# A change to a kernel

A Trainium2 kernel in Tile. Each change is traced through the code before it is run; then its result is given, and at the end why.

## The inputs

From the reference program:

~~~python
kernel_name = 'mk_xattn_ffn_d2_seqx_r4_1a9d7b'
~~~

The reference program's inputs, by name, type and shape:

~~~text
x: float32 [4, 512, 512]
ctx_1024: float32 [4, 512, 256]
L0_xattn_in_proj_w: float32 [512, 256]
L0_xattn_conv_w: float32 [512, 4]
L0_xattn_conv_b: float32 [512]
L0_xattn_x_proj_w: float32 [48, 512]
L0_xattn_dt_proj_w: float32 [512, 16]
L0_xattn_dt_proj_b: float32 [512]
L0_xattn_A_log: float32 [512, 16]
L0_xattn_D: float32 [512]
L0_ffn_gate_weight: float32 [64, 512]
L0_ffn_gate_up_proj: float32 [64, 384, 512]
L0_ffn_down_proj: float32 [64, 512, 192]
L0_ffn_similarity: float32 [64, 64]
L1_xattn_Wq: float32 [512, 2048]
L1_xattn_Wk: float32 [256, 2048]
L1_xattn_Wv: float32 [256, 2048]
L1_xattn_Wo: float32 [2048, 512]
L1_xattn_gq: float32 [128]
L1_xattn_gk: float32 [128]
L1_ffn_w1: float32 [2048, 512]
L1_ffn_w2: float32 [512, 2048]
~~~

## The kernel

This version passes the check below. Parts that the changes do not touch are left out, as marked.

~~~python
from contextlib import ExitStack
import concourse.bass as bass
import concourse.tile as tile
from concourse import mybir
from concourse._compat import with_exitstack
from concourse.masks import make_identity
F32 = mybir.dt.float32
F16 = mybir.dt.float16
BF16 = mybir.dt.bfloat16
I16 = mybir.dt.int16
I32 = mybir.dt.int32
U32 = mybir.dt.uint32
# ... lines 13 to 17 left out
P = 128
B, S, DM = 4, 512, 512
NT = B * S // P
NC = DM // P
CTX = 256
EPS = 1e-5
DS, DC, DR = 16, 4, 16
NG = 4
E, TOPK, SEL, FI = 64, 8, 4, 192
THRESH = 0.5
FL = FI - P
ROOMS = ((352, 2), (328, 4), (312, 8), (300, 12), (292, 16), (284, 24), (276, 30), (268, 36),
         (264, 40), (256, 46), (248, 54), (240, 58), (232, E))
THREE = 40
LESS = [(m - less, end) for (m, end), less in zip(ROOMS, [m for m, _ in ROOMS[1:]] + [0])]
ROOM = [next(m for m, end in ROOMS if i < end) for i in range(E)]
BASE = [2 * i + min(i, THREE) for i in range(E + 1)]
ROWS = [sum(ROOM[:i]) for i in range(E + 1)]
NB = BASE[E]
# ... lines 37 to 43 stand in the diff
class Common:
    def __init__(self, tc, pool):
        nc = tc.nc
        self.tc, self.nc, self.pool = tc, nc, pool
        self.ident = pool.tile([P, P], F32, name="ident")
        make_identity(nc, self.ident)
        self.ones = pool.tile([P, P], F32, name="ones")
        nc.vector.memset(self.ones, 1.0)
        self.half = pool.tile([P, 1], F32, name="mhalf")
        nc.vector.memset(self.half, -0.5)
    def gains(self, w):
        nc, pool = self.nc, self.pool
        g = pool.tile([HD, 2], F32, name="gains")
        nc.gpsimd.dma_start(g[:, 0:1], w["gq"])
        nc.gpsimd.dma_start(g[:, 1:2], w["gk"])
        self.gkq = pool.tile([HD, 1], F32, name="gkq")
        nc.gpsimd.tensor_tensor(self.gkq, g[:, 0:1], g[:, 1:2], ALU.mult)
        nc.gpsimd.tensor_scalar(self.gkq, self.gkq, HD ** -0.5, None, ALU.mult)
def rsqrt(nc, pool, out, v, tag):
    shape = list(out.shape)
    r = pool.tile(shape, F32, name=f"rs_r_{tag}", tag=f"rs_r_{tag}")
    t = pool.tile(shape, F32, name=f"rs_t_{tag}", tag=f"rs_t_{tag}")
    nc.scalar.activation(t, v, AF.Sqrt)
    nc.vector.reciprocal(r, t)
    nc.vector.tensor_tensor(t, r, r, ALU.mult)
    nc.vector.tensor_tensor(t, t, v, ALU.mult)
    nc.vector.tensor_scalar(t, t, -0.5, 1.5, ALU.mult, ALU.add)
    nc.vector.tensor_tensor(out, r, t, ALU.mult)
def layernorm_stats(nc, pool, xs, tag):
    n = len(xs)
    mv = pool.tile([P, n, 2], F32, name=f"mv_{tag}", tag=f"mv_{tag}")
    for i, x in enumerate(xs):
# ... lines 76 to 81 left out
    rsqrt(nc, pool, rstd, ve, tag)
    return mv, rstd
class Plan:
    def __init__(self):
        self.steps, self.count, self.now = [], 0, 0
    def at(self, time, f, *a):
        self.steps.append((time, self.count, f, a))
# ... lines 89 to 95 left out
class Stats:
    def __init__(self, cm, x_all, pool, work):
        self.cm, self.x_all, self.work = cm, x_all, work
        self.all = [pool.tile([P, 2, 4], F32, name=f"s_all{i}") for i in range(NT // 2)]
        self.rstd, self.nmr = ([t[:, :, k] for t in self.all] for k in (2, 3))
    def pair(self, i):
        nc = self.cm.nc
        mv, rstd, nmr = self.all[i], self.rstd[i], self.nmr[i]
        for t in range(2):
            st = self.work.tile([P, 6], F32, name="s_st")
            nc.vector.bn_stats(st, self.x_all[:, 2 * i + t, :])
# ... lines 107 to 112 left out
class Gate:
    W = E + SEL
    def __init__(self, cm, x_all, w, dr, const, work, rows, turned, psum, stats):
        self.cm, self.x_all, self.dr, self.stats = cm, x_all, dr, stats
# ... lines 117 to 120 left out
        self.four = const.tile([P, TOPK], F32, name="four")
        nc.vector.memset(self.four, 2.0)
        self.s = {}
    def norm(self, t):
        nc = self.nc
        n, i = divmod(t, 2)
        xn = self.s[t] = self.rows.tile([P, DM], F32, name="g_xn")
        nc.scalar.activation(xn, self.x_all[:, t, :], AF.Identity,
                             bias=self.stats.nmr[n][:, i:i + 1],
                             scale=self.stats.rstd[n][:, i:i + 1])
        nc.sync.dma_start(self.dr["xn"][t * P:(t + 1) * P, :], xn)
    def turn(self, t):
# ... lines 133 to 175 left out
def ssm_phase(ctx, cm, x_all, w, kv, router_stats):
    tc, nc = cm.tc, cm.nc
    pool = {n: ctx.enter_context(tc.tile_pool(name=f"a_p{n}", bufs=n)) for n in (1, 2, 3, 4, 5, 6)}
    cp = ctx.enter_context(tc.tile_pool(name="a_const", bufs=1))
    small = ctx.enter_context(tc.tile_pool(name="a_small", bufs=2))
    dp = ctx.enter_context(tc.tile_pool(name="a_dram", bufs=1, space=DRAM))
    ps = ctx.enter_context(tc.tile_pool(name="a_ps", bufs=1, space=PSUM))
    py = ctx.enter_context(tc.tile_pool(name="a_py", bufs=1, space=PSUM))
    pda = ctx.enter_context(tc.tile_pool(name="a_pda", bufs=2, space=PSUM))
    KC = CTX // P
    NP = DS // 2
# ... lines 187 to 217 left out
    for at, rows_ in ((slice(0, DR), slice(0, DR)), (slice(R // 2, R), slice(DR, DR + 2 * DS))):
# ... lines 219 to 252 left out
            nc.tensor.matmul(pin, winT[:, k, c * P:(c + 1) * P], s["ctx"][:, k, DC - 1:],
                             start=k == 0, stop=k == KC - 1)
    def take_conv_0(c):
# ... lines 256 to 261 left out
        nc.scalar.activation(u, pin, AF.Identity, bias=vecs["conv_b"][:, c:c + 1],
                             scale=vecs["conv_w"][:, c, DC - 1:])
# ... lines 264 to 274 left out
    def fold(c):
        t = wsc[c] = pool[3].tile([P, DC, CTX], F32, name="wsc", tag="dBu" if c < 3 else "hc")
        for j in range(DC):
            scale = vecs["conv_w"][:, c, j:j + 1]
# ... lines 279 to 315 left out
    def silu_gz(b):
        s = st[b]
        for c in range(NC):
            gz = pool[5].tile([P, S], F32, name="gz")
            nc.scalar.activation(gz, x_all[:, b * NC + c, :], AF.Silu, bias=s["nmr"][:, c:c + 1],
                                 scale=s["rstd"][:, c:c + 1])
# ... lines 322 to 332 left out
        for name, row in (("bb", g * NG), ("cb", DS + g * NG)):
# ... lines 334 to 373 left out
    def load_wv(n):
        g = n // (S // P) % (H // HG)
        cols = slice(g * HG * HD, (g + 1) * HG * HD)
# ... lines 377 to 381 left out
        at = slice(DC - 1 + kc * P, DC - 1 + (kc + 1) * P)
        for k in range(KC):
            nc.tensor.matmul(pv, st[b]["ctx"][:, k, at], Wv[:, k, :], start=k == 0,
                             stop=k == KC - 1)
# ... lines 386 to 399 left out
    def decays(q, early=False):
        if q < len(seq) and q not in dAs:
# ... lines 402 to 404 left out
            for j in range(2):
                n = 2 * i + j
                nc.scalar.activation(dAs[q][:, j, :], st[b]["delta"][c], AF.Exp,
                                     scale=negA[:, c, n:n + 1])
# ... lines 409 to 435 left out
    def direct(b, c):
        st[b]["Du"] = pool[1].tile([P, S], F32, name="Du")
        nc.scalar.activation(st[b]["Du"], st[b]["u"][c], AF.Copy, scale=vecs["D"][:, c:c + 1])
# ... lines 439 to 449 left out
        t = pool[1].tile([P, NC, P], F32, name="yg")
# ... lines 451 to 497 left out
    keys = Keys(cm, w, kv, cm.k_small, lambda n: pool[1].tile([P, S], F32, name=f"k_{n}",
                                                              tag={"sq": "e", "kT": "wt"}[n]),
                key_bank, lambda b: (st[b]["ctx"], DC - 1))
# ... lines 501 to 577 left out
    for q, (b, c, i) in enumerate(seq):
# ... lines 579 to 584 left out
        if i == 3:
            direct(b, c)
# ... lines 587 to 594 left out
        late = 6 if c == NC - 1 or q < NP else 1
        if i == late + 1:
# ... lines 597 to 599 left out
        if i == late:
# ... lines 601 to 629 left out
def moe_phase(ctx, cm, x_all, w, kv, dr, router_stats, out):
    tc, nc = cm.tc, cm.nc
    keep = ctx.enter_context(tc.tile_pool(name="b_keep", bufs=1))
    dp = ctx.enter_context(tc.tile_pool(name="b_dram", bufs=1, space=DRAM))
    y_dram = dp.tile([ROWS[E], DM], F32, name="y_dram")
    z_dram = dp.tile([NOV * P, DM], F32, name="z_dram")
    r = dict(wk=keep.tile([P, NT, TOPK], F32, name="wk"),
             pos=keep.tile([P, NT, TOPK], I32, name="pos"),
# ... lines 638 to 642 left out
    tern = Ternary(cm, keep, w)
    late = ctx.enter_context(tc.tile_pool(name="b_late", bufs=1))
    with ExitStack() as es:
        more = es.enter_context(tc.tile_pool(name="b_more", bufs=1))
        keys = Keys(cm, w, kv, cm.k_small, None, None, None)
        with tc.manual_schedule(), tc.tile_pool(name="e_w", bufs=4) as wp:
            ex = Experts(cm, w, dr, y_dram, r, wp)
            route(cm, x_all, w, dr, router_stats, r, more, late, keys, ex)
            ctx_k = ex.run(tern, more, late, keys, kv)
        many = nc.values_load(r["many"][0:1, 0:1], min_val=0, max_val=NOV)
# ... lines 653 to 659 stand in the diff
    for t in range(NT):
        for k in range(TOPK):
            combine_slot(cm, gp, x_all, y_dram, wk, pos, t, k)
def combine_slot(cm, pool, x_all, y_dram, wk, pos, t, k):
    nc = cm.nc
    yg = gather(nc, pool, "yg", DM, y_dram[:, :], pos[:, t, k:k + 1])
    nc.vector.scalar_tensor_tensor(x_all[:, t, :], yg, wk[:, t, k:k + 1], x_all[:, t, :],
                                   ALU.mult, ALU.add)
@with_exitstack
def route(ctx, cm, x_all, w, dr, router_stats, r, more, late, keys, ex):
    tc, nc = cm.tc, cm.nc
    cp = ctx.enter_context(tc.tile_pool(name="r_const", bufs=1))
    p2 = ctx.enter_context(tc.tile_pool(name="r_p2", bufs=2))
    p3 = ctx.enter_context(tc.tile_pool(name="r_p3", bufs=3))
    ps = ctx.enter_context(tc.tile_pool(name="r_ps", bufs=1, space=PSUM))
    pt2 = ctx.enter_context(tc.tile_pool(name="r_pt", bufs=2, space=PSUM))
# ... lines 676 to 678 left out
    LOW, SL = 11, TOPK
# ... lines 680 to 683 left out
    def iota(shape, name, pattern, mult=0, dtype=I32, long=False):
        t = late.tile(shape, dtype, name=name, tag="hq") if long else cp.tile(shape, dtype, name=name)
        gp.iota(t, pattern=pattern, base=0, channel_multiplier=mult)
        return t
    def cast(t, name, dtype=F32):
        f = c[name] = cp.tile(list(t.shape), dtype, name=name)
# ... lines 690 to 700 left out
    def made(name, shape, pattern, mult=0, dtype=F32):
# ... lines 702 to 715 left out
    router = Gate(cm, x_all, w, dr, cp, p2, p3, pt2, pl1, router_stats)
    nc.sync.dma_start(sim, w["similarity"])
    k_ctx = cp.tile([P, CTX // P, S], F32, name="k_ctx")
    heads = list(range(H // 2, H))
    banks = dict(pk="k", kpss="k")
    def load_keys():
        nc.sync.dma_start(k_ctx, w["ctxT"][:, S:2 * S].rearrange("(k p) s -> p k s", p=P))
        keys.load(H // 2, H, late, "hid")
    keys.row = lambda n: cp.tile([P, S], F32, name=f"k_{n}")
    keys.psum = lambda shape, name: pl1.tile(shape, F32, name=name, tag=banks[name])
    keys.ctx = lambda b: (k_ctx, 0)
    def some_key(pk="k", kpss="g_plT"):
        banks.update(pk=pk, kpss=kpss)
        keys.task(1, heads.pop(0))
    m48 = r["m48"] = more.tile([P, NT, 2, E], F16, name="m48")
    mT = late.tile([E, NT, P], F16, name="mT", tag="Th")
# ... lines 732 to 734 left out
    def count(t):
# ... lines 736 to 739 left out
        h, i = divmod(t, HALF)
# ... lines 741 to 807 left out
        at = slice(h * HALF, (h + 1) * HALF)
# ... lines 809 to 815 left out
        at = slice(h * HALF, (h + 1) * HALF)
        v = p2.tile([P, HALF, TOPK], I32, name="v")
        vec.tensor_scalar(v, top[:, at, :], -1.0, None, ALU.add)
        for out, op, by in ((col, ALU.arith_shift_right, 7), (lin, ALU.bitwise_and, P - 1)):
# ... lines 820 to 833 left out
        act.activation(ot, ol, AF.Copy, scale=c["tok"][:, t:t + 1])
        c["ot", t], c["ob", t] = ot, ob
    def tokens(t):
        if t == 0:
            c["list"] = pt2.tile([P, 3 * E], F32, name="plist", tag="pt")
# ... lines 839 to 853 left out
        ks = cp.tile([E, E], F32, name="keys")
# ... lines 855 to 858 left out
        c["at"] = cp.tile([E, E], F16, name="at")
        vec.tensor_scalar(c["at"], c["e"][0:E, :], place, None, ALU.is_equal)
# ... lines 861 to 866 left out
    def to_places():
# ... lines 868 to 874 left out
        pk = ps.tile([P, 3, E], F32, name="ptok", tag="big1")
# ... lines 876 to 884 left out
    made("bias", [1, HALF, E], [[0, HALF], [1 << LOW, E]], 0, BF16)
# ... lines 886 to 897 left out
    for t in range(2):
        ahead("norm", t)
        ahead("turn", t)
# ... lines 901 to 903 left out
    for t in range(0, NT, 2):
        ahead("turn", t + 2)
# ... lines 906 to 910 left out
        ahead("turn", t + 3)
# ... lines 912 to 961 left out
    plan.run()
    assert not heads
class Keys:
    KC = CTX // P
    KB = S // P
    def __init__(self, cm, w, kv, small, row, psum, ctx, direct=None):
        self.cm, self.nc, self.w, self.kv = cm, cm.nc, w, kv
        self.small, self.row, self.psum, self.ctx, self.direct = small, row, psum, ctx, direct
# ... lines 970 to 976 stand in the diff
                                   self.w["Wk"][:, cols].rearrange("(k p) e -> p k e", p=P))
        for h in range(h0, h1):
            self.wk[h] = t[:, :, (h - h0) * HD:(h - h0 + 1) * HD]
    def task(self, b, h):
        ctx, at = self.ctx(b)
        pk = self.psum([HD, S], "pk")
        for k in range(self.KC):
            self.nc.tensor.matmul(pk, self.wk[h][:, k, :], ctx[:, k, at:at + S], start=k == 0,
                                  stop=k == self.KC - 1)
        self.pk = b, h, pk
    def evict(self):
        if self.pk is None:
            return
        b, h, pk = self.pk
        sq, kT = self.row("sq"), self.row("kT")
        self.nc.scalar.activation(sq, pk, AF.Square)
        self.nc.scalar.activation(kT, pk, AF.Copy, scale=self.cm.gkq)
        self.nc.sync.dma_start(self.kv["k"][b, h], kT)
        self.pk, self.sq = None, (b * H + h, sq)
    def squares(self):
        if self.sq is None:
            return
        i, sq = self.sq
        pss = self.psum([P, self.KB], "kpss")
        for j in range(self.KB):
            self.nc.tensor.matmul(pss[:, j:j + 1], sq[:, j * P:(j + 1) * P], self.cm.ones[:, 0:1],
                                  start=True, stop=True)
        self.sq, self.pss = None, (i, pss)
    def take(self):
        if self.pss is None:
            return
        i, pss = self.pss
# ... lines 1009 to 1015 stand in the diff
        self.pss = None
def gather(nc, pool, name, width, table, index):
    n = index.shape[0]
    t = pool.tile([P, width], F32, name=name)
    nc.gpsimd.indirect_dma_start(out=t[0:n, :], out_offset=None, in_=table,
                                 in_offset=bass.IndirectOffsetOnAxis(ap=index, axis=0))
    return t
class Expert:
    def __init__(self, cm, wp, sp, yp, ps, pg, po, w, xn_dram):
        self.cm, self.nc = cm, cm.nc
        self.wp, self.sp, self.yp, self.ps, self.pg, self.po = wp, sp, yp, ps, pg, po
        self.w, self.xn_dram = w, xn_dram
    def load(self, widx, toks):
        s = {}
        self.load_rows(s, toks)
        self.load_weights(s, widx)
        return s
    def load_rows(self, s, toks):
        s["n"] = [t.shape[0] for t in toks]
        s["xg"] = [gather(self.nc, self.wp, f"xg{min(j, 1)}", DM, self.xn_dram[:, :], t)
                   for j, t in enumerate(toks)]
# ... lines 1037 to 1042 left out
    def turn_x(self, s, j):
# ... lines 1044 to 1075 left out
    def down(self, s, outs):
        nc, n, h, wd, W = self.nc, s["n"], s["h"], s["wd"], DM // 2
        rows = [slice(j * P, j * P + m) for j, m in enumerate(n)]
        halves = slice(0, FL), slice(FL, P)
        narrow = len(n) == 3 and n[2] <= P // 2
        wide = n[:2] if narrow else n
        pos = [self.po.tile([P, DM], F32, name="po") for _ in n]
        for j, m in enumerate(wide):
            nc.tensor.matmul(pos[j][0:m, :], h[:, 0, rows[j]], wd[:, 0, :], start=True, stop=False)
        if narrow:
            parts = [(pos[2][i * FL:i * FL + n[2], 0:W], slice(i * W, (i + 1) * W))
                     for i in range(2)]
            for out, at in parts:
                nc.tensor.matmul(out, h[:, 0, rows[2]], wd[:, 0, at], start=True, stop=False)
            for (out, at), half in zip(parts, halves):
                nc.tensor.matmul(out, h[half, 1, rows[2]], wd[half, 1, at], start=False, stop=True)
        for j, m in enumerate(wide):
            half = halves[j % 2]
            nc.tensor.matmul(pos[j][0:m, :], h[half, 1, rows[j]], wd[half, 1, :], start=False,
                             stop=True)
        for j, (m, out) in enumerate(zip(n, outs)):
            yo = self.yp.tile([P, DM], F32, name="yo")
            if narrow and j == 2:
                for (po, at), half, copy in zip(parts, halves,
# ... lines 1100 to 1103 left out
            else:
                (nc.scalar.copy if j == 1 else nc.vector.tensor_copy)(yo[0:m, :], pos[j][0:m, :])
                nc.sync.dma_start(out, yo[0:m, :])
class Experts:
    def __init__(self, cm, w, dr, y_dram, r, wp):
        self.cm, self.w, self.dr, self.y_dram, self.r, self.wp = cm, w, dr, y_dram, r, wp
# ... lines 1110 to 1119 left out
    def run(self, tern, more, late, keys, kv):
        with ExitStack() as es:
            return self.run_in(es, tern, more, late, keys, kv)
    def run_in(self, ctx, tern, more, late, keys, kv):
        cm, ex, st = self.cm, self.ex, self.st
        tc = cm.tc
        ex.sp = ctx.enter_context(tc.tile_pool(name="e_s", bufs=2))
        ex.yp = ctx.enter_context(tc.tile_pool(name="e_y", bufs=3))
        ex.ps = ctx.enter_context(tc.tile_pool(name="e_ps", bufs=2, space=PSUM))
        ex.pg = ctx.enter_context(tc.tile_pool(name="e_pg", bufs=3, space=PSUM))
        ex.po = ctx.enter_context(tc.tile_pool(name="e_po", bufs=3, space=PSUM))
        tp = ctx.enter_context(tc.tile_pool(name="e_t", bufs=2))
        kp = ctx.enter_context(tc.tile_pool(name="e_k", bufs=1))
        key_list, ctx_k = key_tasks(keys, self.w, kp, late, ex.ps)
        slots, norms = slot_tasks(cm, self.dr, kv, self.r, more, ex.ps)
        tasks = slots + tern.tasks(tp, ex.ps) + norms
# ... lines 1136 to 1140 left out
        for i in range(E + 2):
# ... lines 1142 to 1144 left out
            for m in range(3):
                if 1 <= i <= E:
                    ex.gate_up(st[i - 1], m)
                if i < E:
                    ex.turn_x(st[i], m)
            if i >= 2 and key_list:
                key_list.pop(0)()
            if i >= 2:
                ends = list(range(ROWS[i - 2], ROWS[i - 1], P)) + [ROWS[i - 1]]
                ex.down(st[i - 2], [self.y_dram[r0:r1, :] for r0, r1 in zip(ends, ends[1:])])
                while tasks and done < (i - 1) * many / QUOTA:
                    tasks.pop(0)()
                    done += 1
            keys.squares()
        assert not tasks and not key_list
# ... lines 1160 to 1188 stand in the diff
    vec, gp, act, pe = nc.vector, nc.gpsimd, nc.scalar, nc.tensor
    c = {}
    codes, chosen = r["codes"], r["chosen"]
    wt = r["weights"] = pool.tile([P, NT, E], F32, name="wt")
    tmp = pool.tile([P, NT, E], F32, name="slot_tmp")
    LOW = 11
    top = pool.tile([P, NT, TOPK], F32, name="slot_top")
    def rooms():
        place, room, nov = r["place"], r["room"], r["nov"]
        t = pool.tile([E, 1], F32, name="s_t")
        for n, (less, end) in enumerate(LESS):
            out = room if n == 0 else t
            vec.tensor_scalar(out, place, float(end), float(less), ALU.is_lt, ALU.mult)
# ... lines 1202 to 1207 left out
        first = c["first"] = pool.tile([E, 1], F32, name="s_first")
        for n, (less, end) in enumerate(LESS):
            out = first if n == 0 else t
            vec.tensor_scalar(out, place, float(end), float(less), ALU.min, ALU.mult)
            if n > 0:
                vec.tensor_tensor(first, first, t, ALU.add)
# ... lines 1214 to 1219 left out
        vec.tensor_tensor(first, first, e, ALU.subtract)
# ... lines 1221 to 1224 left out
    def row(name):
        d = pool.tile([E, E], F32, name="s_diag")
        vec.tensor_scalar(d, cm.ident[0:E, 0:E], c[name], None, ALU.mult)
        pp = ps.tile([P, E], F32, name="prow", tag="pt")
        pe.matmul(pp, cm.ones[0:E, :], d, start=True, stop=True)
        c[name] = pool.tile([P, E], F32, name=f"s_{name}_row")
        vec.tensor_copy(c[name], pp)
    def load():
        nc.sync.dma_start(wt, dr["z"][:, :, 0, 0:E].rearrange("t p e -> p t e"))
# ... lines 1234 to 1242 left out
    def remap(q):
        at = slice(q * NC, (q + 1) * NC)
# ... lines 1245 to 1253 left out
    def inside(n):
# ... lines 1255 to 1258 left out
        elif n == 2:
            vec.tensor_tensor(codes, codes, bmid(c["first"], NT), ALU.add)
# ... lines 1261 to 1265 left out
    def weight(k, n):
# ... lines 1267 to 1271 left out
        else:
            vec.tensor_reduce(r["wk"][:, :, k:k + 1], tmp, AX.X, ALU.add)
# ... lines 1274 to 1276 left out
        vec.tensor_tensor(r["wk"], r["wk"], f, ALU.mult)
        vec.tensor_scalar(f, top, -1.0, 0.0, ALU.add, ALU.max)
        vec.tensor_copy(r["pos"], f)
    KB = S // P
    late = {b * H + h for b, h in KEYS_LATE}
    cols = []
# ... lines 1283 to 1288 left out
    def key_norms(step):
        if step == 0:
            c["rk"] = pool.tile([P, n], F32, name="krk")
# ... lines 1292 to 1317 left out
def rest(ctx, cm, x_all, w, xn_dram, z_dram, r, many):
    tc, nc = cm.tc, cm.nc
    vec, gp = nc.vector, nc.gpsimd
    cp = ctx.enter_context(tc.tile_pool(name="o_const", bufs=1))
    p2 = ctx.enter_context(tc.tile_pool(name="o_p2", bufs=2))
    shape = [P, NT, TOPK]
    def iota(shape, name, pattern, mult=0, dtype=F32):
# ... lines 1325 to 1337 left out
    with tc.tile_pool(name="o_ps", bufs=1, space=PSUM) as ps:
# ... lines 1339 to 1366 left out
        ef, inner, over, wo, row = (cp.tile(shape, F32, name=f"o_{n}")
# ... lines 1368 to 1389 left out
        pos = cp.tile(shape, I32, name="o_pos")
# ... lines 1391 to 1393 left out
        parts = []
        for name, op, by in (("blk", ALU.arith_shift_right, 7), ("lin", ALU.bitwise_and, P - 1)):
# ... lines 1396 to 1401 left out
        for t in range(NT):
            for k in range(TOPK):
                ob = p2.tile([P, NOV], F16, name="o_ob")
                vec.tensor_scalar(ob, iota_b16, parts[0][:, t, k:k + 1], None, ALU.is_equal)
                ol = p2.tile([P, P], F16, name="o_ol")
                vec.tensor_scalar(ol, iota_p16, parts[1][:, t, k:k + 1], tokf[:, t:t + 1],
                                  ALU.is_equal, ALU.mult)
                nc.tensor.matmul(ptok, ol, ob, start=t == 0 and k == 0,
                                 stop=t == NT - 1 and k == TOPK - 1)
# ... lines 1411 to 1424 left out
    ps = ctx.enter_context(tc.tile_pool(name="o_eps", bufs=1, space=PSUM))
    pg = ctx.enter_context(tc.tile_pool(name="o_pg", bufs=3, space=PSUM))
    ex = Expert(cm, wp, wp, wp, ps, pg, ps, w, xn_dram)
    with tc.For_i(0, many, 1) as i:
        at = wp.tile([P, 2], I32, name="o_at")
        vec.tensor_copy(at[:, 0:1], tok[:, bass.ds(i, 1)])
        vec.tensor_copy(at[:, 1:2], widx[:, bass.ds(i, 1)])
        s = ex.load(at[:, 1:2], [at[:, 0:1]])
        ex.turn_x(s, 0)
# ... lines 1434 to 1436 left out
    combine(cm, x_all, z_dram, wo, pos)
class Ternary:
    def __init__(self, cm, keep, w):
        self.cm, self.w = cm, w
# ... lines 1441 to 1445 left out
    def tasks(self, pool, ps):
        cm, nc = self.cm, self.cm.nc
        L = NC * DH // (2 * NC)
        def load(n, c):
            t = pool.tile([P, L], F32, name="wf")
            if n == 0:
                nc.sync.dma_start(t, self.w["w1T"][c // 2 * P:(c // 2 + 1) * P,
                                                   c % 2 * L:(c % 2 + 1) * L])
            else:
                k = L // DM
                src = self.w["w2T"].rearrange("(k p) o -> p k o", p=P)
                nc.sync.dma_start(t.rearrange("p (k o) -> p k o", k=k),
                                  src[:, c * k:(c + 1) * k, :])
            return t
        loads = [(n, c) for n in range(2) for _ in range(2) for c in range(2 * NC)]
        ready = []
        def fetch():
            if loads:
                ready.append(load(*loads.pop(0)))
        def add(n, c):
            nc.vector.tensor_reduce(self.part[n][:, c:c + 1], ready.pop(0), AX.X, ALU.add,
                                    apply_absolute_value=True)
            fetch()
# ... lines 1469 to 1475 left out
        def round_(n, c):
# ... lines 1477 to 1479 left out
            nc.scalar.activation(self.out[n][:, c * L:(c + 1) * L], t, AF.Copy, bias=-MAGIC)
            fetch()
        nc.vector.tensor_copy(self.identb, cm.ident)
        calls = [(fetch,), (fetch,)]
        for n in range(2):
            calls += [(add, n, c) for c in range(2 * NC)] + [(mean, n)]
            calls += [(round_, n, c) for c in range(2 * NC)]
        return [lambda f=f, a=a: f(*a) for f, *a in calls]
def quantize(nc, out, t, scale):
# ... lines 1489 to 1495 stand in the diff
    pmm = ctx.enter_context(tc.tile_pool(name="c_pmm", bufs=3, space=PSUM))
    psc = ctx.enter_context(tc.tile_pool(name="c_psc", bufs=2, space=PSUM))
    ptr = ctx.enter_context(tc.tile_pool(name="c_ptr", bufs=2, space=PSUM))
    pav = ctx.enter_context(tc.tile_pool(name="c_pav", bufs=1, space=PSUM))
    W4 = HG * HD
    KB = S // P
    NG4 = H // HG
    half = pool[1].tile([P, HG], F32, name="half")
    nc.vector.memset(half, -0.5)
    groups = [(b, g) for b in range(B) for g in range(NG4)]
    heads = [(b, g, h) for b, g in groups for h in range(HG)]
    xnTs, st = {}, {}
    ks, vs, eTs, oTs, es = {}, {}, {}, {}, {}
    rows = [(t, k) for t in range(NT) for k in range(TOPK)]
    ygs = []
    def fetch(n, into=None):
        for _ in range(n):
            t, k = rows.pop(0)
            yg = pool[4].tile([P, DM], F32, name="yg") if into is None else into
            nc.gpsimd.indirect_dma_start(
                out=yg, out_offset=None, in_=y_dram[:, :],
                in_offset=bass.IndirectOffsetOnAxis(ap=pos[:, t, k:k + 1], axis=0))
            ygs.append((yg, t, k))
    def add(n):
        for _ in range(n):
            yg, t, k = ygs.pop(0)
            nc.vector.scalar_tensor_tensor(x_all[:, t, :], yg, wk[:, t, k:k + 1], x_all[:, t, :],
                                           ALU.mult, ALU.add)
    def stats(t, name):
        sts = small.tile([P, 6], F32, name=f"st_{name}")
        nc.vector.bn_stats(sts, x_all[:, t, :])
        mv = small.tile([P, 2], F32, name=f"mv_{name}")
        nc.vector.bn_aggr(mv, sts)
        ve = small.tile([P, 1], F32, name=f"ve_{name}")
        nc.gpsimd.tensor_scalar(ve, mv[:, 1:2], EPS, None, ALU.add)
        rstd = small.tile([P, 1], F32, name=f"rstd_{name}")
        nc.gpsimd.tensor_tensor(rstd, ve, half[:, 0:1], ALU.pow)
        st[name, t] = mv, rstd
    def normed(t, name):
        mv, rstd = st.pop((name, t))
        xn = st[name, t] = pool[1].tile([P, DM], F32, name=f"xn_{name}")
        nc.vector.tensor_scalar(xn, x_all[:, t, :], mv[:, 0:1], rstd, ALU.subtract, ALU.mult)
        return xn
    def turn_x(t):
# ... lines 1540 to 1545 left out
    def load_q(j):
# ... lines 1547 to 1552 left out
    def load_o(b, g):
        s = st[b, g]
        s["Wo"] = pool[2].tile([P, HG, DM], F32, name="Wo")
        nc.sync.dma_start(s["Wo"], w["Wo"][g * W4:(g + 1) * W4, :].rearrange("(h p) e -> p h e",
                                                                             p=P))
    def load_kv(n):
        if n < len(heads):
            b, g, h = heads[n]
            kT = pool[3].tile([HD, S], F32, name="kT")
            nc.sync.dma_start(kT, kv["k"][b, g * HG + h])
            rk = pool[2].tile([HD, S], F32, name="rk")
            first = (b * H + g * HG + h) * KB
            r = kv["r"][first:first + KB, :].rearrange("n p -> (n p)")
            nc.sync.dma_start(rk, r.unsqueeze(0).to_broadcast([HD, S]))
# ... lines 1567 to 1576 stand in the diff
        pq = pmm.tile([P, HG, HD], F32, name="pq", tag="pmm")
        for c in range(NC):
            nc.tensor.matmul(pq.rearrange("p h d -> p (h d)"), xnTs[b * NC + i][:, c, :],
                             s["Wq"][:, c, :], start=c == 0, stop=c == NC - 1)
        sq = pool[1].tile([P, HG, HD], F32, name="sq")
        nc.scalar.activation(sq, pq, AF.Square)
        s["q"] = pq, sq
    def norm_q(b, g):
        pq, sq = st[b, g]["q"]
        ms = small.tile([P, HG], F32, name="qms")
        nc.vector.tensor_reduce(ms, sq, AX.X, ALU.add)
        rq = small.tile([P, HG], F32, name="rq")
        nc.gpsimd.tensor_scalar(ms, ms, 1.0 / HD, EPS, ALU.mult, ALU.add)
        nc.gpsimd.tensor_tensor(rq, ms, half, ALU.pow)
        st[b, g]["q"] = pq, rq
    def scale_q(b, g):
        pq, rq = st[b, g]["q"]
        qn = st[b, g]["q"] = pool[1].tile([P, HG, HD], F32, name="qn")
        nc.vector.tensor_tensor(qn, pq, rq.unsqueeze(2).to_broadcast([P, HG, HD]), ALU.mult)
    def turn_q(b, g, i):
        s = st[b, g]
        if i == 0:
            s["qT"] = pool[2].tile([HD, HG, S], F32, name="qT")
        qn = s.pop("q")
        pt = ptr.tile([P, HG, P], F32, name="pqt", tag="pt")
        for h in range(HG):
            nc.tensor.transpose(pt[:, h, :], qn[:, h, :], cm.ident)
        nc.scalar.copy(s["qT"][:, :, i * P:(i + 1) * P], pt)
    def scores(n, i):
        b, g, h = heads[n]
        pscore = psc.tile([P, S], F32, name="psc")
        nc.tensor.matmul(pscore, st[b, g]["qT"][:, h, i * P:(i + 1) * P], ks[n],
                         start=True, stop=True)
        mx = small.tile([P, 1], F32, name="mx")
        nc.vector.tensor_reduce(mx, pscore, AX.X, ALU.max, negate=True)
        e = pool[3].tile([P, S], F32, name="e")
        tot = small.tile([P, 1], F32, name="tot")
        nc.scalar.activation(e, pscore, AF.Exp, bias=mx, accum_out=tot)
        es[n, i] = e, tot
    def weights(n, i):
# ... lines 1617 to 1619 left out
    def turn(n, i):
        if i == 0:
            eTs[n] = pool[1].tile([P, KB, S], F32, name="eT")
        e, _ = es.pop((n, i))
        pt = ptr.tile([P, KB, P], F32, name="pet", tag="pt")
        for kc in range(KB):
            nc.tensor.transpose(pt[:, kc, :], e[:, kc * P:(kc + 1) * P], cm.ident)
        nc.scalar.copy(eTs[n][:, :, i * P:(i + 1) * P], pt)
    def values(n):
        po = pav.tile([HD, S], F32, name="po")
        eT, v = eTs.pop(n), vs.pop(n)
        for kc in range(KB):
            nc.tensor.matmul(po, v[:, kc, :], eT[:, kc, :], start=kc == 0, stop=kc == KB - 1)
        oTs[n] = pool[7].tile([HD, S], F32, name="oT")
        nc.scalar.copy(oTs[n], po)
    def project(j, i, pool=pmm, tag="pmm"):
        b, g = groups[j]
        px = pool.tile([P, DM], F32, name="px", tag=tag)
        for h in range(HG):
            nc.tensor.matmul(px, oTs[j * HG + h][:, i * P:(i + 1) * P], st[b, g]["Wo"][:, h, :],
                             start=h == 0, stop=h == HG - 1)
        st["px", i] = px
    def take_projected(j, i):
        xv = x_all[:, groups[j][0] * NC + i, :]
# ... lines 1644 to 1646 left out
    w1 = tern.out[0].rearrange("p (c o) -> p c o", c=NC)
    w2 = tern.out[1].rearrange("p (k o) -> p k o", k=NH)
    ff = {}
    def scales(mx, wm, name):
        nc.vector.tensor_scalar(mx, mx, EPS, None, ALU.max)
        sc = small.tile([P, 1], F32, name=f"sc{name}")
        nc.vector.reciprocal(sc, mx)
        nc.vector.tensor_scalar(sc, sc, 127.0, None, ALU.mult)
        de = small.tile([P, 1], F32, name=f"de{name}")
        nc.vector.tensor_scalar(de, mx, 1.0 / 127.0, wm, ALU.mult, ALU.mult)
        return sc, de
    def turn_b(qT, q, n, name):
        pt = ptr.tile([P, n, P], BF16, name=f"pt{name}", tag="pt")
        for c in range(n):
            nc.tensor.transpose(pt[:, c, :], q[:, c * P:(c + 1) * P], tern.identb)
# ... lines 1662 to 1667 left out
    def ffn_xq(t):
        sc, de = ff.pop(t)
        xq = pool[1].tile([P, DM], BF16, name="xq")
        quantize(nc, xq, st.pop(("d", t)), sc)
        ff[t] = de, xq
    def ffn_xT(t):
        de, xq = ff.pop(t)
        xT = pool[1].tile([P, NC, P], BF16, name="Tx")
        turn_b(xT, xq, NC, "x")
        ff[t] = de, xT
    def ffn_up(t, half):
        if half == 0:
            de, xT = ff.pop(t)
            turn = t >= NT - NC and t % 2
            hid = (pool[1] if turn else late).tile([P, DH], F32, name="hid",
# ... lines 1683 to 1686 left out
        hid = ff[t][0]
# ... lines 1688 to 1693 left out
    def ffn_max(t, n):
        hid, hmx = ff[t]
        nc.vector.tensor_reduce(hmx[:, n:n + 1], hid[:, n * CH:(n + 1) * CH], AX.X, ALU.max,
                                apply_absolute_value=True)
    def ffn_h(t):
        hid, hmx = ff.pop(t)
        mx = small.tile([P, 1], F32, name="mxb")
        nc.vector.tensor_reduce(mx, hmx, AX.X, ALU.max)
        turn = t >= NT - NC and t % 2
        hq = (pool[2] if turn else late).tile([P, DH], BF16, name="hq", tag="qT" if turn else "hq")
        ff[t] = hid, hq, *scales(mx, tern.mean[1], "b")
    def ffn_hq(t, n):
        hid, hq, sc, de = ff[t]
        at = slice(n * CH, (n + 1) * CH)
        quantize(nc, hq[:, at], hid[:, at], sc)
    def ffn_hT(t, n):
        hid, hq, sc, de = ff[t]
        if n == 0:
            ff["hT"] = late.tile([P, NH, P], BF16, name="Th")
        turn_b(ff["hT"][:, n * 8:(n + 1) * 8, :], hq[:, n * 8 * P:(n + 1) * 8 * P], 8, "h")
# ... lines 1714 to 1719 left out
    def ffn_y(t):
        *_, de = ff.pop(t)
        po = ff.pop(("po", t))
        y = ff[t] = pool[1].tile([P, DM], F32, name="y", tag="sq" if t >= NT - NC else "xn_d")
        nc.vector.scalar_tensor_tensor(y, po, de, x_all[:, t, :], ALU.mult, ALU.add)
    def store(t):
        nc.sync.dma_start(out[t * P:(t + 1) * P, :], ff.pop(t))
    front, back = {}, {}
    def put(where, u, f, *a):
        where.setdefault(u, []).append((f, *a))
    last = len(groups) - 1
    for n, (b, g, h) in enumerate(heads):
        j = n // HG
        u = n * KB
        if j < last and j > 0:
            after = groups[j + 1]
            put(front, u + 1, queries, *after, h)
            put(back, u + 2, norm_q, *after)
            put(back, u + 3, scale_q, *after)
            put(front, u + 4, turn_q, *after, h)
        if j > 0:
            put(front, u + 4, project, j - 1, h)
            put(back, u + 5, take_projected, j - 1, h)
        if h == 0:
            put(back, u, load_q, j + 2)
            put(back, u + 1, load_o, b, g)
        put(back, u + 3, load_kv, n + 3)
        put(back, u + 3, norm_k, n + 2)
        at = n % H
        if b + 1 < B:
            for k in range(3):
                if 0 <= 3 * (at - 2) + k < NC * TOPK:
                    put(back, u + k, add, 1)
            if 0 <= 3 * (at - 1) < NC * TOPK:
                put(back, u + 2, fetch, min(3, NC * TOPK - 3 * (at - 1)))
            if at >= 11 and at < 15:
                t = (b + 1) * NC + at - 11
                put(back, u + 1, stats, t, "c")
                put(back, u + 3, normed, t, "c")
                put(front, u + 4, turn_x, t)
        if b > 0 and h == 1:
            t = (b - 1) * NC + g
            put(back, u + 2, stats, t, "d")
            put(back, u + 4, ffn_x, t)
            put(back, u + 5, ffn_xq, t)
            put(front, u + 6, ffn_xT, t)
            put(front, u + 7, ffn_up, t, 0)
            put(front, u + 11, ffn_up, t, 1)
            for k, at in enumerate((8, 9, 12, 12)):
                put(back, u + at, ffn_max, t, k)
            put(back, u + 12, ffn_h, t)
            for k in range(4):
                put(back, u + 13 + k // 2, ffn_hq, t, k)
            put(front, u + 14, ffn_hT, t, 0)
            put(front, u + 15, ffn_hT, t, 1)
            put(front, u + 15, ffn_down, t, 0)
            put(front, u + 19, ffn_down, t, 1)
            put(back, u + 20, ffn_y, t)
            put(back, u + 21, store, t)
    def do(where, u):
        for f, *a in where.pop(u, []):
# ... lines 1781 to 1787 stand in the diff
        return (late.tile([P, S], F32, name="k_kT", tag="Th") if n == "kT" else
                pool[1].tile([P, S], F32, name="k_sq", tag="xn_d"))
    def key_bank(shape, name):
        if name == "kpss":
            return pav.tile(shape, F32, name=name, tag="po")
# ... lines 1793 to 1836 stand in the diff
        nc.scalar.copy(rows, pr)
        for b in (2, 3):
            at = (b * H + first) * KB
# ... lines 1840 to 1846 stand in the diff
        f(*a)
    load_q(2)
# ... lines 1849 to 1861 stand in the diff
            scores(n, i)
        if i == 2:
            values(n - 1)
        turn(*divmod(u - 2, KB))
        do(front, u)
        if n < len(heads):
            weights(*divmod(u - 1, KB))
        do(back, u)
        if u == len(heads) * KB:
            weights(*divmod(u - 1, KB))
    values(len(heads) - 1)
    for u in range(u + 1, u + 10):
        do(front, u)
        do(back, u)
    assert not front
    t0 = (B - 1) * NC
    def first(i):
# ... lines 1879 to 1882 left out
    for i in range(2):
        first(i)
# ... lines 1885 to 1887 left out
    for i in range(NC + 1):
# ... lines 1889 to 1913 left out
        if i + 2 < NC:
            first(i + 2)
@with_exitstack
def whole(ctx, tc, io):
    nc = tc.nc
    keep = ctx.enter_context(tc.tile_pool(name="keep", bufs=1))
    x_all = keep.tile([P, NT, DM], F32, name="x_all")
    cm = Common(tc, keep)
    dp = ctx.enter_context(tc.tile_pool(name="kv", bufs=1, space=DRAM))
    kv = dict(v=dp.tile([B, H // HG, P, S // P, HG * HD], F32, name="v_dram"),
              k=dp.tile([B, H, HD, S], F32, name="k_dram"),
              ms=dp.tile([P, B * H * (S // P)], F32, name="ms_dram"),
              r=dp.tile([B * H * (S // P), P], F32, name="r_dram"))
    dr = dict(xn=dp.tile([B * S, DM], F32, name="xn_dram"),
              z=dp.tile([NT, P, 3, Gate.W], F32, name="z_dram"))
    cm.k_small = ctx.enter_context(tc.tile_pool(name="k_small", bufs=2))
    stats = Stats(cm, x_all, keep, cm.k_small)
    with tc.manual_schedule():
        ssm_phase(cm, x_all, io, kv, stats)
    moe_phase(cm, x_all, io, kv, dr, stats, io["out"])
def kernel(**inputs):
# ... lines 1935 to 1942 left out
    cols = np.r_[0:FI, FI + P:2 * FI, FI:FI + P]
# ... lines 1944 to 1980 left out
~~~

## The check

Each version is built for the chip and then run in the instruction-level simulator with its race detector on. The run must end, and the outputs must be finite and agree with the reference within bounds. A version can fail by a data race, a semaphore race, a deadlock, NaN or inf, wrong values, a read of memory that it has not written, or a refusal by the build. The simulator fills memory that was never written with NaN and refuses most reads of bytes that still belong to an earlier tile. Tile gives a tile its slot at its first write; tiles of one tag take their slots in the order in which the code first writes them, while other ready work may be reordered; a deadlock over slots is found when the kernel is built.

## Change 1, to the kernel above

~~~diff
--- before.py
+++ after.py
@@ -37,7 +37,7 @@
 NOV = (B * S * TOPK - (ROOM[-1] - P + 1)) // P
 H, HD = 16, 128
 HG = 4
-KEYS_LATE = [(b, h) for b in (2, 3) for h in range(8, H)]
+KEYS_LATE = [(b, h) for b in (2, 3) for h in range(6, H)]
 DH = 2048
 RESET = 1e30
 MAGIC = 12582912.0
@@ -653,7 +653,7 @@
         with tc.If(many > 0):
             rest(cm, x_all, w, dr["xn"], z_dram, r, many)
     with tc.manual_schedule():
-        attend(cm, x_all, w, kv, y_dram, r["wk"], r["pos"], tern, late, ctx_k, keys.wk, out)
+        attend(cm, x_all, w, kv, y_dram, r["wk"], r["pos"], tern, late, ctx_k, keys, out)
 @with_exitstack
 def combine(ctx, cm, x_all, y_dram, wk, pos):
     gp = ctx.enter_context(cm.tc.tile_pool(name="b_comb", bufs=8))
@@ -970,7 +970,7 @@
         self.wk = {}
         self.pk = self.sq = self.pss = None
     def load(self, h0, h1, pool, tag):
-        t = pool.tile([P, self.KC, (h1 - h0) * HD], F32, name="k_w", tag=tag)
+        t = self.w_tile = pool.tile([P, self.KC, (h1 - h0) * HD], F32, name="k_w", tag=tag)
         for h in range(h0, h1, HG):
             cols = slice(h * HD, min(h + HG, h1) * HD)
             self.nc.sync.dma_start(t[:, :, cols.start - h0 * HD:cols.stop - h0 * HD],
@@ -1009,7 +1009,7 @@
         if self.direct is None:
             ms = self.small.tile([P, self.KB], F32, name="k_ms")
         else:
-            ms, self.direct = self.direct[:, 0:self.KB], self.direct[:, self.KB:]
+            ms = self.direct(*divmod(i, H))
         self.nc.scalar.activation(ms, pss, AF.Copy, bias=EPS, scale=1.0 / HD)
         if self.direct is None:
             self.nc.sync.dma_start(self.kv["ms"][:, i * self.KB:(i + 1) * self.KB], ms)
@@ -1160,29 +1160,23 @@
         return ctx_k
 def key_tasks(keys, w, pool, late, ps):
     nc = keys.nc
-    left = [(b, h) for b in (2, 3) for h in (6, 7)] + [(1, h) for h in range(3, H // 2)]
-    late_b = KEYS_LATE[0][0]
+    left = [(1, h) for h in range(3, H // 2)]
     ctx = {}
     keys.row = lambda n: pool.tile([P, S], F32, name=f"k_{n}")
     keys.psum = lambda shape, name: ps.tile(shape, F32, name=name, tag="pt")
     keys.ctx = lambda b: (ctx[b], 0)
-    def load(b0, h0, b, h):
-        if b != b0:
-            t = ctx[b] = late.tile([P, CTX // P, S], F32, name="k_ctx",
-                                   tag="hq" if b > late_b else "Th")
-            nc.sync.dma_start(t, w["ctxT"][:, b * S:(b + 1) * S].rearrange("(k p) s -> p k s",
-                                                                           p=P))
-        if h // (2 * HG) != h0 // (2 * HG):
-            h0 = h // (2 * HG) * 2 * HG
-            keys.load(h0, h0 + 2 * HG, late, "hid")
+    def load(b, tag):
+        ctx[b] = late.tile([P, CTX // P, S], F32, name="k_ctx", tag=tag)
+        nc.sync.dma_start(ctx[b], w["ctxT"][:, b * S:(b + 1) * S].rearrange("(k p) s -> p k s", p=P))
     def task(n):
         keys.task(*left[n])
         keys.evict()
-        if n + 1 < len(left):
-            load(*left[n], *left[n + 1])
-        else:
-            load(*left[n], late_b, KEYS_LATE[0][1])
-    load(-1, -1, *left[0])
+        if n + 1 == len(left):
+            load(2, "Th")
+            keys.load(H // 2, H, late, "hid")
+    load(1, "Th")
+    keys.load(0, H // 2, late, "hid")
+    load(3, "hq")
     return [lambda n=n: task(n) for n in range(len(left))], ctx
 def slot_tasks(cm, dr, kv, r, pool, ps):
     nc = cm.nc
@@ -1489,7 +1483,7 @@
     nc.vector.tensor_scalar(t, t, scale, MAGIC, ALU.mult, ALU.add)
     nc.gpsimd.tensor_scalar(out, t, -MAGIC, 1.0, ALU.add, ALU.mult)
 @with_exitstack
-def attend(ctx, cm, x_all, w, kv, y_dram, wk, pos, tern, late, ctx_k, wk_k, out):
+def attend(ctx, cm, x_all, w, kv, y_dram, wk, pos, tern, late, ctx_k, made, out):
     tc, nc = cm.tc, cm.nc
     pool = {n: ctx.enter_context(tc.tile_pool(name=f"c_p{n}", bufs=n)) for n in (1, 2, 3, 4, 7)}
     small = ctx.enter_context(tc.tile_pool(name="c_small", bufs=3))
@@ -1567,10 +1561,10 @@
             vs[n] = pool[4].tile([P, KB, HD], F32, name="v")
             nc.sync.dma_start(vs[n], kv["v"][b, g, :, :, h * HD:(h + 1) * HD])
             ks[n] = kT, rk
-    def norm_k(n):
+    def norm_k(n, engine=nc.gpsimd):
         if n < len(heads):
             kT, rk = ks[n]
-            nc.gpsimd.tensor_tensor(kT, kT, rk, ALU.mult)
+            engine.tensor_tensor(kT, kT, rk, ALU.mult)
             ks[n] = kT
     def queries(b, g, i):
         s = st[b, g]
@@ -1781,7 +1775,11 @@
             f(*a)
     n_ms = len(KEYS_LATE) * KB
     ms = pool[1].tile([P, n_ms], F32, name="k_ms")
+    first = KEYS_LATE[0][1]
     inside = [False]
+    def column(b, h):
+        n = ((b - 2) * (H - first) + h - first) * KB
+        return ms[:, n:n + KB]
     def key_row(n):
         if not inside[0]:
             return pool[7].tile([P, S], F32, name=f"k_{n}", tag="oT")
@@ -1793,44 +1791,51 @@
         return (pmm.tile(shape, F32, name=name, tag="pmm") if inside[0] else
                 psc.tile(shape, F32, name=name, tag="psc"))
     keys = Keys(cm, w, kv, small, key_row, key_bank,
-                lambda b: (ctx_k[b], 0), direct=ms)
-    keys.wk = wk_k
-    first = KEYS_LATE[0][1]
+                lambda b: (ctx_k[b], 0), direct=column)
+    keys.wk = made.wk
+    order = [(b, h) for h in list(range(8, H)) + [6, 7] for b in (2, 3)]
+    def load_last():
+        t = made.w_tile[:, :, 0:2 * HD]
+        nc.sync.dma_start(t, w["Wk"][:, first * HD:(first + 2) * HD].rearrange("(k p) e -> p k e",
+                                                                               p=P))
+        for n in range(2):
+            keys.wk[first + n] = t[:, :, n * HD:(n + 1) * HD]
     load_q(0)
-    load_kv(0)
     steps = []
     def later(time, f, *a):
         steps.append((time, len(steps), f, a))
-    GAP, FLIGHT = 1.25, 3.5
+    GAP, FLIGHT, TILE = 1.25, 5, 12
     wide = pool[1].tile([P, KB, S], F32, name="yg_first", tag="eT")
-    for n in range(NC * TOPK):
-        later(n * GAP, fetch, 1, wide[:, n - KB] if KB <= n < 2 * KB else None)
-        later(n * GAP + FLIGHT, add, 1)
     for i in range(NC):
-        end = (i + 1) * TOPK * GAP + FLIGHT
+        for k in range(TOPK):
+            later(i * TILE + k * GAP, fetch, 1, wide[:, k - KB] if k >= KB and i < 2 else None)
+            later(i * TILE + k * GAP + FLIGHT, add, 1)
+        end = i * TILE + TOPK * GAP + FLIGHT - 0.5
         later(end, stats, i, "c")
-        later(end + 2.5, normed, i, "c")
-        later(end + 3, turn_x, i)
-        for g, t in ((0, end + 4), (1, end + 9)):
+        later(end + 2, normed, i, "c")
+        later(end + 2.6, turn_x, i)
+        for g, t in ((0, end + 3.5), (1, end + 8.5)):
             later(t, queries, 0, g, i)
-            later(t + 5.5, norm_q, 0, g)
-            later(t + 8, scale_q, 0, g)
-            later(t + 8.5, turn_q, 0, g, i)
-        later(end + 14, scores, 0, i)
+            later(t + 5, norm_q, 0, g)
+            later(t + 7.3, scale_q, 0, g)
+            later(t + 7.8, turn_q, 0, g, i)
+        later(end + 13, scores, 0, i)
         if i < KB - 1:
-            later(end + 18, weights, 0, i)
+            later(end + 17, weights, 0, i)
         if i < KB - 2:
-            later(end + 19, turn, 0, i)
-    for f, n, time in ((load_q, 1, 6), (load_kv, 1, 12), (load_kv, 2, 18),
-                       (norm_k, 0, 20.5), (norm_k, 1, 30.5), (norm_k, 2, 40.5)):
+            later(end + 18, turn, 0, i)
+    for f, n, time in ((load_kv, 0, 8.1), (load_q, 1, 13.3), (load_kv, 1, 17), (load_kv, 2, 25)):
         later(time, f, n)
+    later(24, load_last)
+    for n in range(3):
+        later(20.5 + 12 * n, norm_k, n, nc.vector)
     def some_keys(b, h):
         keys.task(b, h)
         keys.squares()
         keys.evict()
         keys.take()
     def last_keys():
-        rsqrt(nc, small, ms, ms, "late")
+        rsqrt(nc, pool[1], ms, ms, "late")
         pr = ptr.tile([n_ms, P], F32, name="pkr", tag="pt")
         nc.tensor.transpose(pr, ms, cm.ident)
         rows = pool[1].tile([n_ms, P], F32, name="k_rows", tag="xn_d")
@@ -1840,7 +1845,7 @@
             nc.sync.dma_start(kv["r"][at:at + n_ms // 2, :],
                               rows[(b - 2) * n_ms // 2:(b - 1) * n_ms // 2, :])
     for i in range(H // 2):
-        later(2.6 * i if i < 7 else 22, some_keys, *KEYS_LATE[i])
+        later(2.6 * i if i < 7 else 22, some_keys, *order[i])
     later(26, keys.squares)
     later(26.5, keys.take)
     for *_, f, a in sorted(steps, key=lambda x: x[:2]):
@@ -1849,13 +1854,14 @@
     load_o(0, 0)
     load_kv(3)
     inside[0] = True
-    for i in range(H // 2):
+    rest = order[H // 2:]
+    for i, (b, h) in enumerate(rest):
         u = KB * (i + 1) + 3
-        put(front, u, keys.task, *KEYS_LATE[H // 2 + i])
+        put(front, u, keys.task, b, h)
         put(back, u, keys.evict)
         put(front, u + 1, keys.squares)
         put(back, u + 1, keys.take)
-    put(back, KB * (H // 2 + 1) + 4, last_keys)
+    put(back, KB * (len(rest) + 1) + 4, last_keys)
     for u in range(KB, len(heads) * KB + 2):
         n, i = divmod(u, KB)
         if n < len(heads):
~~~

### Trace

1. The diff, hunk by hunk.
- `KEYS_LATE` starts at head 6: 20 entries instead of 16.
- `moe_phase` passes `keys` instead of `keys.wk`.
- `Keys.load` records `self.w_tile`.
- `take` gets its columns from `self.direct(*divmod(i, H))`.
- `key_tasks`: `left` is five tasks of b=1; ctx tiles go to late tags "Th" (1), "hq" (3), "Th" (2), weights to "hid".
- `attend` has the parameter `made`; `norm_k` takes an engine.
- New `column`, `order` and `load_last`; new times for fetch, add, queries, scores, loads.
- `last_keys` takes rsqrt temporaries from `pool[1]`.
- The main loop runs `rest = order[8:]`, and `last_keys` moves.

2. Do the widened columns fit? n_ms = 20*4 = 80. `column(b, h)` gives ((b-2)*10 + h-6)*4: (2,6) is 0:4, (2,15) is 36:40, (3,6) is 40:44, (3,15) is 76:80. The transpose gives 80 rows. The stores take rows 0:40 for b=2 and 40:80 for b=3, at (b*16+6)*4, which is 152 and 216. Every column has one writer before `last_keys`, since `order` holds all 20 pairs. This agrees.

3. `direct` is called with `divmod(i, H)`, where `evict` stored i = b*H + h. So b and h return unchanged. For the earlier `Keys` objects `direct=None` holds, and the first branch remains. Closed. How `key_norms` splits the remaining 176 columns lies in left-out lines.

4. `key_tasks` order. `load(1, "Th")`, `keys.load(0, 8)` and `load(3, "hq")` come first; tasks (1,3) to (1,7) read ctx[1] and heads 3 to 7. After task 4, `load(2, "Th")` follows the last matmul on ctx[1], and `keys.load(8, 16)` follows the last on heads 0 to 7. The tag order Th: ctx[1], ctx[2] has no late reader of ctx[1]. The loop over i has 64 trips with i >= 2, so five pops fit. At entry to `attend`, ctx[2] holds "Th", ctx[3] holds "hq", and heads 8 to 15 hold "hid".

5. The start-up schedule. Tile 0 fetches at 0, 1.25, ..., 8.75; adds at 5, ..., 13.75; `end` is 14.5, so stats follow the last add. With `pool[4]`, the add of k and the fetch of k+4 share one time; the add is inserted first, so the sort places it first. The slices of `wide` are refetched for tile 1 at 17, after the tile 0 adds at 10 to 13.75. The last add from `wide` is at 25.75, before `turn(0, 0)` at 32.5 claims tag "eT". Holds.

6. Are k and rk ready? `load_kv(0)` at 8.1, `norm_k(0)` at 20.5, `scores(0, 0)` at 27.5. `load_kv(2)` at 25 takes the third rk in two slots, after `norm_k(0)` has read the first. `norm_k(1)` at 32.5 and `norm_k(2)` at 44.5 follow their loads at 17 and 25. The vector engine may multiply these two SBUF tiles. Nothing open.

7. Does `load_last` overwrite weights still needed? It writes `made.w_tile[:, :, 0:2 * HD]`, which is heads 8 and 9. `order` starts (2,8), (3,8), (2,9), (3,9), at times 0, 2.6, 5.2, 7.8; the load is at 24. These are accesses of one tile, so Tile orders the DMA behind the matmuls. Heads 6 and 7 are read only in the main loop. The next "hid" tile, from `ffn_up`, comes at u = 68 + 7 = 75, after the last key task. Closed.

8. The late keys inside the loop. `order[0:8]` covers heads 8 to 11 for b = 2 and 3, with `inside[0]` False, so rows come from `pool[7]`, tag "oT". `rest` is (2,12), (3,12), (2,13), (3,13), (2,14), (3,14), (2,15), (3,15), (2,6), (3,6), (2,7), (3,7): tasks at u = 7, 11, 15, ..., 51. `last_keys` is at 4*13+4 = 56, after the take at 52.

9. Which slots do these tasks use? With `inside[0]` True, `key_row("kT")` returns `late.tile([P, S], F32, name="k_kT", tag="Th")`. The pool is `tc.tile_pool(name="b_late", bufs=1)`, so tag "Th" has one slot. That slot holds ctx[2], written by `load(2, "Th")`. Is ctx[2] finished by the first such kT?

10. Trip i=0, u=7: `keys.task(2, 12)` reads `ctx_k[2]`; then `keys.evict` writes k_kT by `nc.scalar.activation(kT, pk, AF.Copy, ...)`, its first write, which needs the "Th" slot. Trip i=2, u=15: `keys.task(2, 13)` again reads `ctx_k[2]`. So do trips 4, 6, 8 and 10, the last at u=47. The slot comes free only after all accessors of ctx[2], including the matmul at u=47. Before the change the second eight were `KEYS_LATE[8:]`, all b=3, whose ctx is in "hq"; no reader of "Th" remained. The interleaved `order` removes that property, and `key_row` is unchanged.

11. Can the kT write simply be delayed to u=47? The section is under `tc.manual_schedule()`. So the `AF.Exp` of `scores` and the copies of `turn` after u=7 stand behind the activation on ScalarE. The tensor engine's matmuls at u=15 need ScalarE output: `turn` transposes `e`, and `values` reads `eTs`, both made by ScalarE. Further, the next k_kT tile at u=11 needs the same single slot. So activation(u=7) waits for matmul(u=47), which waits for later activations behind activation(u=7). That is a cycle.

12. Could it be a stale read instead? Tile releases a tile only after all of its accessors, so k_kT does not take the slot early, and no bytes of ctx[2] are overwritten. The slot request cannot be met, and that is found at the build.

13. Weighing. Columns, weights, fetches and normalised keys hold up. The one fault is certain on every schedule: the single "Th" slot is asked for k_kT at u=7 while ctx[2] has readers until u=47. The forecast is a slot deadlock, reported when the kernel is built.

Verdict before the run: it deadlocks (chance of passing: 4 in 100).

### Result

The version deadlocked.

~~~text
DeadlockException: Deadlock detected!
Tile k_kT_13091 (needed by I-13093, InstActivation from kernel.py::993) is waiting for a slot of tag 'Th' of pool 'b_late' (bufs=1); all of that tag's slots are held by k_ctx_6104.
Tile psc_13133 (needed by I-13134, InstMatmult from kernel.py::1602) is waiting for a slot of tag 'psc' (without tag= or offset=, a tile's tag is its name) of pool 'c_psc' (bufs=2); all of that tag's slots are held by psc_13095, psc_13117.
Tile yg_13165 (needed by I-13168, InstDMACopy from kernel.py::1509) is waiting for a slot of tag 'yg' (without tag= or offset=, a tile's tag is its name) of pool 'c_p4' (bufs=4); all of that tag's slots are held by yg_13057, yg_13061, yg_13157, yg_13161.
If the tiles on a line above must be live at the same time, raise bufs= for their tag or give some of them another tag.
  line 1983, in kernel: with tile.TileContext(nc) as tc:
~~~

## Trying a fix

Steps 9 to 11 found this. The message's `k_kT_13091` is the first in-loop `kT`, and `k_ctx_6104` is `ctx[2]`, still needed by the b=2 tasks of `rest`. The repair keeps the order and gives `kT` a slot idle at each `evict`.

~~~diff
--- before.py
+++ after.py
@@ -1784,5 +1784,5 @@
         if not inside[0]:
             return pool[7].tile([P, S], F32, name=f"k_{n}", tag="oT")
-        return (late.tile([P, S], F32, name="k_kT", tag="Th") if n == "kT" else
+        return (pool[1].tile([P, S], F32, name="k_kT", tag="sq") if n == "kT" else
                 pool[1].tile([P, S], F32, name="k_sq", tag="xn_d"))
     def key_bank(shape, name):
~~~

Tag "sq" already has a slot of the same size, 2 KiB per partition. In the loop `queries` writes it at u = 4m+1 and `norm_q` reads it at 4m+2; each `kT` is written at 4m+3 and only its store reads it, so no wait points to later work. No space is added. What remains is the changed start-up, the longer use of `pmm` and `po`, and left-out lines such as the split of 176 columns in `key_norms`. Chance of passing: 84 in 100.

The patched version passed the check.

The run confirms that `k_kT` in tag "sq" no longer waits for ctx[2], and that the doubts of the forecast about start-up, PSUM and `key_norms` do not fail in the simulator; the patched version was not run on a chip. The patch cures the fault and keeps the whole change. It adds a wait: the next `sq` of `queries` must wait for the store of `kT`. A separate tag in `pool[1]` would take 2 KiB more per partition; this was not tried.

## Why change 1 failed

The rule: a tile takes a slot of its tag at its first write, as the check says, and Tile frees that slot only after the last use of the tile that holds it. Before the change the second eight late keys were all b=3, whose context sits in "hq", so no reader of "Th" remained when `kT` was first written there. `attend` is traced under `tc.manual_schedule()`, so later ScalarE work cannot pass the waiting write.

On a chip. The build stops while the instructions are being ordered, so no program exists and nothing reaches a chip.

The trace in hindsight. The forecast before the run was right, and steps 9 to 11 decided it. Step 11 traced the cycle through `turn` and `values`; the message shows it closing already at the `psc` slots, which the same blocked `AF.Exp` explains. Step 3 left the split in `key_norms` to left-out lines. The patched version keeps the new `order`, columns, `load_last` and start-up times, so its pass settles the doubt of step 3 for the simulator. Step 12's denial of a stale read agrees with the message.

To carry over. When the order of work over resident tiles is changed, recompute the last use of each tile whose slot is reused, and check that this last use does not itself wait for the first write of the next tile, either directly or through the queue of an in-order engine.
